# A change to a kernel

A Trainium2 kernel in raw Bass. Each change is traced through the code before it is run; then its result is given, and at the end why.

## The inputs

From the reference program:

~~~python
kernel_name = 'mk_vit_tower_cls_d2_tok_img512_r4_559c61'
~~~

The reference program's inputs, by name, type and shape:

~~~text
x: float32 [8, 32, 32, 29]
cls_tok: float32 [1, 1, 128]
L0_tok_W: float32 [29, 128]
L0_attn_Wq: float32 [128, 512]
L0_attn_Wk: float32 [128, 512]
L0_attn_Wv: float32 [128, 1024]
L0_attn_Wo: float32 [1024, 128]
L0_attn_bo: float32 [128]
L0_attn_gamma: float32 [128]
L0_attn_beta: float32 [128]
L0_ffn_W_q: float32 [128, 1024]
L0_ffn_keys: float32 [8, 64, 2, 64]
L0_ffn_down_embed: float32 [16384, 128]
L0_ffn_up_embed: float32 [16384, 128]
L1_attn_kernel: float32 [3, 128, 128]
L1_ffn_r_w1: float32 [128, 32]
L1_ffn_r_b1: float32 [32]
L1_ffn_r_w2: float32 [32, 3]
L1_ffn_r_b2: float32 [3]
L1_ffn_wq0: float32 [128, 128]
L1_ffn_wk0: float32 [128, 128]
L1_ffn_wv0: float32 [128, 128]
L1_ffn_wo0: float32 [128, 128]
L1_ffn_wq1: float32 [128, 128]
L1_ffn_wk1: float32 [128, 64]
L1_ffn_wv1: float32 [128, 64]
L1_ffn_wo1: float32 [128, 128]
L1_ffn_wq2: float32 [128, 128]
L1_ffn_wk2: float32 [128, 16]
L1_ffn_wv2: float32 [128, 16]
L1_ffn_wo2: float32 [128, 128]
~~~

## The kernel

This version passes the check below. Parts that the changes do not touch are left out, as marked.

~~~python
import math
from contextlib import ExitStack
import numpy as np
import concourse.bass as bass
from concourse import mybir
FP32 = mybir.dt.float32
I32 = mybir.dt.int32
ALU = mybir.AluOpType
ACT = mybir.ActivationFunctionType
AX = mybir.AxisListType.X
ds = bass.ds
B = 8
SEQ = 1025
F = 29
D = 128
H0, K0 = 8, 64
NE_HEADS, NKEYS, DKEY, TOPK = 8, 64, 64, 16
H1, K1 = 8, 16
KV_OPTS = (8, 4, 1)
RH = D // 4
T = 114
NT = 9
SP = T * NT
CH = 342
NC = SP // CH
LAST = SEQ - (NT - 1) * T
BANK = 512
RUN = [TOPK // (i + 1) for i in range(TOPK)]
START = [sum(RUN[:i]) for i in range(TOPK)]
NCAND = sum(RUN)
SINGLES = next(i for i in range(TOPK) if RUN[i] == 1)
REMOVED = -3.0e38
TH = NT * NE_HEADS
UNITS = H0 * NT
CHUNKS = H0 * NC
RANK0 = 2048
LN_EPS = 1e-5
POST_EPS = 1e-6
MASKED = -1.0e9
def vit_kernel(nc, x, cls_tok, W, Wq, Wk, Wv, Wo, bo, gamma, beta, W_q, keys, down, up, qkv,
               r_w1, r_b1, r_w2, r_b2, wq, wk, wv, wo, pe, out):
    ctx = ExitStack()
    with ctx:
        def sb(name, shape, dt=FP32):
            return ctx.enter_context(nc.sbuf_tensor(name, shape, dt))
        def signal(name):
            return ctx.enter_context(nc.semaphore(name))
        ps = ctx.enter_context(nc.psum_tensor("ps", [128, 8 * BANK], FP32))
        def banks(first, n, p, w):
            return ps[0:p, first * BANK:(first + n) * BANK].rearrange("p (n w) -> p n w", n=n)[:, :, 0:w]
        ident = sb("ident", [128, 128])
        sum_row = sb("sum_row", [128, 128])
        ones_row = sb("ones_row", [128, 1])
        ones1 = sb("ones1", [1, 128])
        rank_i = sb("rank_i", [T, NT], I32)
        rank = sb("rank", [T, NT])
        base = sb("base", [T, NT, D])
        w_tok = sb("w_tok", [F, D])
        w_q0 = sb("w_q0", [D, H0 * K0])
        w_k0 = sb("w_k0", [D, H0 * K0])
        w_v0 = sb("w_v0", [D, H0 * D])
        w_o0 = sb("w_o0", [D, H0, D])
        bo_t = sb("bo_t", [T, D])
        gamma_t = sb("gamma_t", [T, D])
        beta_t = sb("beta_t", [T, D])
        w_sim = sb("w_sim", [D, 2 * NE_HEADS * NKEYS])
# ... lines 67 to 73 left out
        QKV = 640
# ... lines 75 to 81 left out
        xn = sb("xn", [T, NT, D])
        xnT = sb("xnT", [D, SP])
        y = sb("y", [T, NT, D])
        stats = sb("stats", [T, NT, 6])
        mv = sb("mv", [T, NT, 2])
        rst = sb("rst", [T, 4, NT])
        big = sb("big", [128, 17424])
        ring = sb("ring", [T, 3, SP])
        mring = sb("mring", [T, 3, SP])
        small = sb("small", [128, 64])
        rowmax = sb("rowmax", [T, UNITS])
        rowsum = sb("rowsum", [T, UNITS])
        rrec = sb("rrec", [T, UNITS])
        stage = sb("stage", [128, 2048])
        pt = sb("pt", [T, 2, NT * CH])
        oT = sb("oT", [D, 2, CH])
        qT = big[:, 0:4 * SP].rearrange("p (n s) -> p n s", n=4)
        kT = big[:, 4 * SP:8 * SP].rearrange("p (n s) -> p n s", n=4)
        v0 = big[0:T, 8 * SP:8 * SP + NT * H0 * D].rearrange("p (t n) -> p t n", t=NT)
        NTOP = NT * 2 * NE_HEADS * TOPK
        o = 0
        top = big[0:T, o:o + NTOP].rearrange("p (t s h k) -> p t s h k", t=NT, s=2, h=NE_HEADS)
        o += NTOP
        cand = big[0:T, o:o + TH * NCAND].rearrange("p (g c) -> p g c", g=TH)
        o += TH * NCAND
# ... lines 107 to 143 left out
        xT_ps = signal("xT_ps")
        xT_ready = signal("xT_ready")
        tok_ready = signal("tok_ready")
        xn_ready = signal("xn_ready")
        xnT_ps = signal("xnT_ps")
        xnT_ready = signal("xnT_ready")
        NPROJ = 8 + NT
        proj_ready = signal("proj_ready")
        proj_act = signal("proj_act")
        proj_dve = signal("proj_dve")
        score_ps = signal("score_ps")
        score_sb = signal("score_sb")
        fill_ready = signal("fill_ready")
        masked = signal("masked")
        prob_ready = signal("prob_ready")
        probT_ps = signal("probT_ps")
        probT_sb = signal("probT_sb")
        pv_done = signal("pv_done")
        oT_ready = signal("oT_ready")
        oproj_done = signal("oproj_done")
        y_added = signal("y_added")
        sim_ps = signal("sim_ps")
        sim_read = signal("sim_read")
# ... lines 167 to 206 left out
        PAIRS = 2 * NC * NT * 2
# ... lines 208 to 219 left out
        NLOAD = [0]
        block = ctx.enter_context(nc.Block())
        def end_round(eng, go):
            eng.drain().then_inc(arrived, 1)
            eng.wait_ge(go, 1)
            eng.sem_clear(go)
        @block.sync
        def _(sp):
            def load(dst, src):
                NLOAD[0] += 16
                sp.dma_start(dst, src).then_inc(loaded, 16)
            sp.dma_start(base[:], pe.rearrange("(t p) d -> p t d", p=T)).then_inc(cls_loaded, 16)
            load(w_tok[:], W)
            load(w_q0[:], Wq)
            load(w_k0[:], Wk)
            load(w_v0[:], Wv)
            load(w_o0[:], Wo.rearrange("(h d) n -> d h n", h=H0))
            for t, v in ((bo_t, bo), (gamma_t, gamma), (beta_t, beta)):
                load(t[:], bass.AP(v.tensor, 0, [[0, T], [1, D]]))
            for s in range(2):
                load(big[:, 0:1024].rearrange("p (h s d) -> p h s d", h=NE_HEADS, s=2)[:, :, s, :],
# ... lines 241 to 268 left out
            with sp.Fori(0, B) as b:
                xb = xs[ds(b, 1), :, :].rearrange("b s f -> (b s) f")
                sp.dma_start(xin[1:T, 0, :], xb[0:T - 1, :]).then_inc(x_loaded, 16)
                sp.dma_start(xin[:, 1:NT - 1, :], xb[T - 1:T * (NT - 1) - 1, :]
                             .rearrange("(t p) f -> p t f", p=T)).then_inc(x_loaded, 16)
                sp.dma_start(xin[0:LAST, NT - 1, :], xb[T * (NT - 1) - 1:SEQ - 1, :]).then_inc(x_loaded, 16)
                sp.wait_ge(round_done, 1)
                ob = out[ds(b, 1), :, :].rearrange("b s d -> (b s) d")
                sp.dma_start(ob[0:T * (NT - 1), :].rearrange("(t p) d -> p t d", p=T),
                             y[:, 0:NT - 1, :]).then_inc(stored, 16)
                sp.dma_start(ob[T * (NT - 1):SEQ, :], y[0:LAST, NT - 1, :]).then_inc(stored, 16)
                sp.wait_ge(stored, 32)
                sp.wait_ge(arrived, 4)
# ... lines 282 to 284 left out
        NL = NLOAD[0]
        @block.gpsimd
        def _(pool):
# ... lines 288 to 292 left out
            nc.gpsimd.memset(ones1[:], 1.0)
            nc.gpsimd.memset(mring[:], 0.0).then_inc(pool_setup, 1)
            pool.wait_ge(pool_setup, 1)
            nc.gpsimd.affine_select(out=ident[:], in_=ident[:], compare_op=ALU.not_equal, fill=1.0,
                                    base=0, pattern=[[-1, 128]], channel_multiplier=1)
            nc.gpsimd.affine_select(out=sum_row[:].rearrange("p (j c) -> p j c", c=32),
                                    in_=sum_row[:].rearrange("p (j c) -> p j c", c=32),
                                    compare_op=ALU.not_equal, fill=1.0, base=-K1,
                                    pattern=[[-32, 4], [0, 32]], channel_multiplier=1)
            nc.gpsimd.iota(rank_i[:], pattern=[[-T, NT]], base=RANK0,
                           channel_multiplier=-1).then_inc(pool_setup, 1)
            with pool.Fori(0, B) as b:
                for u in range(UNITS):
                    pool.wait_ge(score_sb, u + 1)
                    if u >= 3:
                        pool.wait_ge(probT_ps, u - 2)
                    nc.gpsimd.tensor_scalar(mring[:, u % 3, 0:SEQ], ring[:, u % 3, 0:SEQ], 0.0,
                                            MASKED * math.sqrt(K0), ALU.is_equal,
                                            ALU.mult).then_inc(fill_ready, 1)
                for k in range(2):
                    pool.wait_ge(rs_part, k + 1)
                    nc.gpsimd.partition_all_reduce(small[0:T, 4 + k:5 + k], small[0:T, 2 + k:3 + k], T,
                                                   bass.bass_isa.ReduceOp.max).then_inc(rs_all, 1)
                end_round(pool, go_pool)
        @block.scalar
        def _(act):
            def copy(dst, src):
                return nc.scalar.activation(dst, src, ACT.Copy)
            with act.Fori(0, B) as b:
                def normed_T(k):
                    act.wait_ge(xnT_ps, k + 1)
                    copy(xnT[:].rearrange("p (c w) -> p c w", c=NC), banks(0, 3, D, CH)).then_inc(xnT_ready, 1)
                act.wait_ge(xT_ps, 1)
                copy(xinT[:].rearrange("p (c w) -> p c w", c=NC), banks(0, 3, F, CH)).then_inc(xT_ready, 1)
                normed_T(0)
                for i in range(0, NPROJ, 2):
                    act.wait_ge(proj_ready, i + 1)
                    if i < 8:
                        dst = (qT if i < 4 else kT)[:, i % 4, :].rearrange("p (c w) -> p c w", c=NC)
                        copy(dst, banks(0, 3, D, CH)).then_inc(proj_act, 1)
                    else:
                        copy(v0[:, i - 8, :], ps[0:T, 0:2 * BANK]).then_inc(proj_act, 1)
                for s in range(UNITS + 8):
                    if s < UNITS:
                        act.wait_ge(score_ps, s + 1)
                        if s >= 3:
                            act.wait_ge(masked, s - 2)
                        copy(ring[:, s % 3, :].rearrange("p (c w) -> p c w", c=NC),
                             banks(0, 3, T, CH)).then_inc(score_sb, 1)
                    u = s - 1
                    if 0 <= u < UNITS:
                        act.wait_ge(masked, u + 1)
                        nc.scalar.activation(mring[:, u % 3, 0:SEQ], mring[:, u % 3, 0:SEQ], ACT.Exp,
                                             bias=rowmax[:, u:u + 1], scale=-1.0,
                                             accum_out=rowsum[:, u:u + 1]).then_inc(prob_ready, 1)
                    c = (s - 7) // 3
                    if (s - 7) % 3 == 0 and 0 <= c < CHUNKS:
                        act.wait_ge(pv_done, c + 1)
                        if c >= 2:
                            act.wait_ge(oproj_done, c - 1)
                        copy(oT[:, c % 2, :], ps[:, 6 * BANK:6 * BANK + CH]).then_inc(oT_ready, 1)
                normed_T(1)
                act.wait_ge(hexp_ps, 1)
                nc.scalar.activation(hexp, ps[0:T, 6 * BANK:6 * BANK + NT * NCAND].rearrange(
                    "p (t c) -> p t c", t=NT), ACT.Gelu).then_inc(gelu_done, 1)
                act.wait_ge(logit_ready, 1)
                nc.scalar.activation(prob, prob, ACT.Exp).then_inc(cexp_done, 1)
                act.wait_ge(wexpT_ps, 1)
                copy(wexpT.rearrange("p (c w) -> p c w", c=NC), banks(0, 3, NCAND, CH)).then_inc(wexpT_sb, 1)
                normed_T(2)
                act.wait_ge(q1_ps, 1)
                nc.scalar.activation(q1T.rearrange("p (c w) -> p c w", c=NC), banks(0, 3, D, CH),
                                     ACT.Copy, scale=0.125).then_inc(q1_act, 1)
                for t in range(NT):
                    act.wait_ge(s1_max, t + 1)
                    if t >= 2:
                        act.wait_ge(p1T_ps, t - 1)
                    nc.scalar.activation(mring[:, t % 2, 0:SEQ], ps[0:T, 0:SEQ], ACT.Exp,
                                         bias=rowmax[:, t:t + 1], scale=1.0,
                                         accum_out=rowsum[:, t:t + 1]).then_inc(p1_ready, 1)
                normed_T(3)
                act.wait_ge(route_in, 1)
                nc.scalar.activation(small[0:1, 16:19], small[0:1, 13:16], ACT.Exp,
                                     accum_out=small[0:1, 19:20]).then_inc(route_exp, 1)
                for g in range(2):
                    act.wait_ge(q2_ps, 2 * g + 1)
                    nc.scalar.activation(q2T[:, g, :].rearrange("p (c w) -> p c w", c=NC),
                                         banks(0, 3, D, CH), ACT.Copy, scale=0.25).then_inc(q2_act, 1)
                n = 0
                for gc in range(2 * NC):
                    for kt in range(NT):
                        kk = LAST if kt == NT - 1 else T
                        for j in range(2):
                            act.wait_ge(s3_ps, n + 1)
                            if n >= 3:
                                act.wait_ge(pv3_pair, n - 2)
                            nc.scalar.activation(p2[0:kk, n % 3, :, :], banks(2 * (n % 3), 2, kk, CH),
                                                 ACT.Exp).then_inc(p3_ready, 1)
# ... lines 391 to 393 left out
        def _(dve):
# ... lines 395 to 407 left out
            with dve.Fori(0, B) as b:
                done = [0]
                def link(ins):
                    done[0] += 1
                    ins.then_inc(dve_seq, 1)
                    dve.wait_ge(dve_seq, done[0])
                def rstd_of(src, eps):
                    for t in range(NT):
                        last = nc.vector.bn_stats(stats[:, t, :], src[:, t, :])
                    link(last)
                    for t in range(NT):
                        last = nc.vector.bn_aggr(mv[:, t, :], stats[:, t, :])
                    link(last)
                    r, a, c, v = (rst[:, i, :] for i in range(4))
                    link(nc.vector.tensor_scalar_add(v, mv[:, :, 1], eps))
                    link(nc.vector.tensor_scalar(r.bitcast(I32), v.bitcast(I32), -0.5, 1597463007.0,
                                                 ALU.mult, ALU.add))
                    for _ in range(3):
                        link(nc.vector.tensor_tensor(a, r, r, ALU.mult))
                        link(nc.vector.scalar_tensor_tensor(c, a, -0.5, v, ALU.mult, ALU.mult))
                        link(nc.vector.scalar_tensor_tensor(r, c, 1.5, r, ALU.add, ALU.mult))
                def normalise(dst, src):
                    for t in range(NT):
                        last = nc.vector.tensor_scalar(dst[:, t, :], src[:, t, :], mv[:, t, 0:1],
                                                       rst[:, 0, t:t + 1], ALU.subtract, ALU.mult)
                    return last
                def over_tiles(v):
                    return v[:].rearrange("p (a n) -> p a n", a=1).broadcast_to([T, NT, D])
                def wide(v):
                    return v[:].rearrange("p (c j) d -> p c (j d)", c=NC)
                dve.wait_ge(tok_ready, 1)
                dve.wait_ge(cls_loaded, 32)
                link(nc.vector.tensor_tensor(wide(h), banks(3, 3, T, 3 * D), wide(base), ALU.add))
                rstd_of(h, LN_EPS)
                normalise(xn, h).then_inc(xn_ready, 1)
                dve.wait_ge(xn_ready, 1)
                nc.vector.tensor_tensor(y[:], xn[:], over_tiles(bo_t), ALU.add)
                for i in range(1, NPROJ, 2):
                    dve.wait_ge(proj_ready, i + 1)
                    if i < 8:
                        dst = (qT if i < 4 else kT)[:, i % 4, :].rearrange("p (c w) -> p c w", c=NC)
                        nc.vector.tensor_copy(dst, banks(3, 3, D, CH)).then_inc(proj_dve, 1)
                    else:
                        nc.vector.tensor_copy(v0[:, i - 8, :],
                                              ps[0:T, 3 * BANK:5 * BANK]).then_inc(proj_dve, 1)
                for s in range(UNITS + 11):
                    if s < UNITS:
                        dve.wait_ge(fill_ready, s + 1)
                        nc.vector.tensor_tensor_reduce(
                            out=mring[:, s % 3, 0:SEQ], in0=ring[:, s % 3, 0:SEQ], in1=mring[:, s % 3, 0:SEQ],
                            scale=-1.0 / math.sqrt(K0), scalar=3.0e38, op0=ALU.add, op1=ALU.min,
                            accum_out=rowmax[:, s:s + 1]).then_inc(masked, 1)
                    u = s - 2
                    if 0 <= u < UNITS:
                        c, j = u // 3, u % 3
                        dve.wait_ge(probT_ps, u + 1)
                        if j == 0 and c >= 2:
                            dve.wait_ge(pv_done, c - 1)
                        dst = pt[:, c % 2, :].rearrange("p (i k q) -> p i k q", i=NC, k=3)
                        nc.vector.tensor_copy(dst[:, :, :, T * j:T * (j + 1)],
                                              banks(3, 3, T, CH).rearrange("p i (k q) -> p i k q", k=3)
                                              ).then_inc(probT_sb, 1)
                    c = (s - 9) // 3
                    if (s - 9) % 3 == 0 and 0 <= c < CHUNKS:
                        link(nc.vector.reciprocal(rrec[:, 3 * c:3 * c + 3], rowsum[:, 3 * c:3 * c + 3]))
                        dve.wait_ge(oproj_done, c + 1)
                        for j in range(3):
                            t = (3 * c + j) % NT
                            last = nc.vector.scalar_tensor_tensor(
                                y[:, t, :], ps[0:T, 7 * BANK + j * D:7 * BANK + (j + 1) * D],
                                rrec[:, 3 * c + j:3 * c + j + 1], y[:, t, :], ALU.mult, ALU.add)
                        last.then_inc(y_added, 1)
                dve.wait_ge(y_added, CHUNKS)
                rstd_of(y, POST_EPS)
                link(normalise(y, y))
                link(nc.vector.tensor_tensor(y[:], y[:], over_tiles(gamma_t), ALU.mult))
                link(nc.vector.tensor_tensor(y[:], y[:], over_tiles(beta_t), ALU.add))
                link(nc.vector.tensor_tensor(h[:], h[:], y[:], ALU.add))
                rstd_of(h, LN_EPS)
# ... lines 487 to 521 left out
                nc.vector.tensor_tensor(prob, cand, cand[:, :, 0:1].broadcast_to([T, TH, NCAND]),
                                        ALU.subtract).then_inc(logit_ready, 1)
                dve.wait_ge(cexp_done, 1)
                link(nc.vector.scalar_tensor_tensor(prob, left, REMOVED, prob, ALU.is_equal, ALU.mult))
# ... lines 526 to 530 left out
                dve.wait_ge(gelu_done, 1)
                nc.vector.tensor_tensor(wexp, wexp, hexp, ALU.mult).then_inc(wexp_ready, 1)
                dve.wait_ge(eout_ps, 1)
                link(nc.vector.tensor_tensor(wide(h), banks(3, 3, T, 3 * D), wide(h), ALU.add))
                rstd_of(h, LN_EPS)
                normalise(xn, h).then_inc(xn_ready, 1)
                dve.wait_ge(q1_ps, 2)
                nc.vector.tensor_copy(k1T.rearrange("p (c w) -> p c w", c=NC), banks(3, 3, D, CH)).then_inc(q1_dve, 1)
                dve.wait_ge(q1_dve, 1)
                nc.vector.reduce_sum(small[:, 6:7], k1T[:, 0:SEQ], axis=AX).then_inc(ksum_ready, 1)
                dve.wait_ge(q1_ps, 3)
                nc.vector.tensor_copy(v1.rearrange("p (c j) d -> p c (j d)", c=NC),
                                      banks(0, 3, T, 3 * D)).then_inc(q1_dve, 1)
                dve.wait_ge(rs_ps, 1)
                rs, eq = small[0:T, 20:20 + NT], small[0:T, 30:30 + NT]
# ... lines 546 to 632 left out
                for g in range(2):
# ... lines 634 to 641 left out
                    nc.vector.tensor_reduce(mpad[:, g, :, :].rearrange("p t (j c) -> p t j c", c=32)[:, :, :, K1],
                                            m3[:, g, :, :, :].rearrange("p t c j -> p t j c"), axis=AX,
                                            op=ALU.max, negate=True).then_inc(m_ready, 1)
                for g in range(2):
                    dve.wait_ge(mT_ps, g + 1)
# ... lines 647 to 649 left out
                for n in range(2 * NC):
# ... lines 651 to 656 left out
                    nc.vector.tensor_tensor(o2T[:, g, CH * c:CH * (c + 1)], o2T[:, g, CH * c:CH * (c + 1)],
                                            stage[:, 0:CH], ALU.mult).then_inc(o3_norm, 1)
                dve.wait_ge(y2_ps, 1)
                nc.vector.tensor_tensor(wide(y), banks(0, 3, T, 3 * D), wide(h), ALU.add).then_inc(round_done, 1)
                end_round(dve, go_dve)
        @block.tensor
        def _(pe_):
            def mm(out_, lhsT, rhs, start=True, stop=True):
                return nc.tensor.matmul(out_, lhsT, rhs, start=start, stop=stop)
            pe_.wait_ge(pool_setup, 2)
# ... lines 667 to 681 left out
            with pe_.Fori(0, B) as b:
                def three_chunks(first, lhsT, rhs):
                    for c in range(NC):
                        last = mm(ps[0:lhsT.shape[1], (first + c) * BANK:(first + c) * BANK + CH], lhsT,
                                  rhs[:, CH * c:CH * (c + 1)])
                    return last
                def tokens_T(src, width):
                    for t in range(NT):
                        at = (t // 3) * BANK + (t % 3) * T
                        last = nc.tensor.transpose(ps[0:width, at:at + T], src[:, t, :], ident[0:T, 0:T])
                    return last
                def by_token(first, xT_, rhs):
                    for t in range(NT):
                        at = (first + t // 3) * BANK + (t % 3) * D
                        last = mm(ps[0:T, at:at + D], xT_[:, T * t:T * (t + 1)], rhs)
                    return last
                def normed_T(k):
                    pe_.wait_ge(xn_ready, k + 1)
                    tokens_T(xn, D).then_inc(xnT_ps, 1)
                    pe_.wait_ge(xnT_ready, k + 1)
                pe_.wait_ge(x_loaded, 48)
                tokens_T(xin, F).then_inc(xT_ps, 1)
                pe_.wait_ge(xT_ready, 1)
                by_token(3, xinT, w_tok[:]).then_inc(tok_ready, 1)
                normed_T(0)
                for i in range(NPROJ):
                    side = 3 * (i % 2)
                    if i >= 2:
                        s_, n_ = (proj_act, i // 2) if i % 2 == 0 else (proj_dve, i // 2)
                        pe_.wait_ge(s_, n_)
                    if i < 8:
                        w = (w_q0 if i < 4 else w_k0)[:, D * (i % 4):D * (i % 4 + 1)]
                        three_chunks(side, w, xnT).then_inc(proj_ready, 1)
                    else:
                        for n in range(2):
                            last = mm(ps[0:T, (side + n) * BANK:(side + n + 1) * BANK],
                                      xnT[:, T * (i - 8):T * (i - 7)], w_v0[:, n * BANK:(n + 1) * BANK])
                        last.then_inc(proj_ready, 1)
                pe_.wait_ge(proj_act, (NPROJ + 1) // 2)
                pe_.wait_ge(proj_dve, NPROJ // 2)
                for s in range(UNITS + 9):
                    if s < UNITS:
                        hh, t = s // NT, s % NT
                        r = slice(64 * (hh % 2), 64 * (hh % 2) + 64)
                        if s >= 1:
                            pe_.wait_ge(score_sb, s)
                        three_chunks(0, qT[r, hh // 2, T * t:T * (t + 1)], kT[r, hh // 2, :]).then_inc(score_ps, 1)
                    c, j = (s - 5) // 3, (s - 5) % 3
                    if 0 <= c < CHUNKS:
                        if j == 0:
                            pe_.wait_ge(probT_sb, 3 * c + 3)
                            if c >= 1:
                                pe_.wait_ge(oT_ready, c)
                        for kt in range(3 * j, 3 * j + 3):
                            last = mm(ps[:, 6 * BANK:6 * BANK + CH], v0[:, kt, D * (c // 3):D * (c // 3 + 1)],
                                      pt[:, c % 2, CH * kt:CH * (kt + 1)], start=(kt == 0), stop=(kt == NT - 1))
                        if j == 2:
                            last.then_inc(pv_done, 1)
                    c = (s - 8) // 3
                    if (s - 8) % 3 == 0 and 0 <= c < CHUNKS:
                        pe_.wait_ge(oT_ready, c + 1)
                        if c >= 1:
                            pe_.wait_ge(y_added, c)
                        for j in range(3):
                            last = mm(ps[0:T, 7 * BANK + j * D:7 * BANK + (j + 1) * D],
                                      oT[:, c % 2, T * j:T * (j + 1)], w_o0[:, c // 3, :])
                        last.then_inc(oproj_done, 1)
                    u = s - 2
                    if 0 <= u < UNITS:
                        pe_.wait_ge(prob_ready, u + 1)
                        if u >= 1:
                            pe_.wait_ge(probT_sb, u)
                        for kt in range(NT):
                            at = (3 + kt // 3) * BANK + (kt % 3) * T
                            last = nc.tensor.transpose(ps[0:T, at:at + T], mring[:, u % 3, T * kt:T * (kt + 1)],
                                                       ident[0:T, 0:T])
                        last.then_inc(probT_ps, 1)
                normed_T(1)
                for t in range(NT):
                    at = 6 * BANK + t * NCAND
                    last = mm(ps[0:T, at:at + NCAND], xnT[:, T * t:T * (t + 1)], w_down[:])
                last.then_inc(hexp_ps, 1)
                for t in range(NT):
                    if t >= 2:
# ... lines 766 to 774 left out
                normed_T(2)
                three_chunks(0, w_a1[:, 0, :], xnT).then_inc(q1_ps, 1)
                three_chunks(3, w_a1[:, 1, :], xnT).then_inc(q1_ps, 1)
                pe_.wait_ge(q1_act, 1)
                by_token(0, xnT, w_a1[:, 2, :]).then_inc(q1_ps, 1)
                pe_.wait_ge(ksum_ready, 1)
                for t in range(NT):
# ... lines 782 to 813 left out
                pe_.wait_ge(mean_ready, 1)
                mm(ps[0:RH, 6 * BANK:6 * BANK + 1], rw1[:], small[:, 9:10]).then_inc(r1_ps, 1)
                pe_.wait_ge(r1_ready, 1)
                mm(ps[0:1, 7 * BANK:7 * BANK + 3], small[0:RH, 10:11], rw2[:]).then_inc(r2_ps, 1)
                pe_.wait_ge(onehot, 1)
                mm(ps[:, 6 * BANK:6 * BANK + 3], ones1[:], small[0:1, 50:53]).then_inc(onehot_ps, 1)
                pe_.wait_ge(wsel_ready, 1)
                for g in range(2):
# ... lines 822 to 852 left out
                def values(n):
                    gc, kt, jj = n // (2 * NT), n // 2 % NT, n % 2
                    g = gc // NC
                    kk = LAST if kt == NT - 1 else T
                    pe_.wait_ge(p3_ready, n + 1)
                    if kt == 0 and jj == 0 and gc >= 1:
                        pe_.wait_ge(o3_sb, gc)
                    for i in range(2):
                        j = 2 * jj + i
                        last = mm(ps[32 * j:32 * j + 32, 6 * BANK:6 * BANK + CH], v2[0:kk, kt, 4 * g + j, :],
                                  p2[0:kk, n % 3, i, :], start=(kt == 0), stop=(kt == NT - 1))
                    last.then_inc(pv3_pair, 1)
                def sums(gc):
                    g, c = gc // NC, gc % NC
                    pe_.wait_ge(o3_sb, gc + 1)
                    if gc >= 1:
                        pe_.wait_ge(o3_norm, gc)
                    mm(ps[:, 7 * BANK:7 * BANK + CH], sum_row[:], o2T[:, g, CH * c:CH * (c + 1)]).then_inc(sum_ps, 1)
# ... lines 871 to 897 left out
_INS = ['x', 'cls_tok', 'L0_tok_W', 'L0_attn_Wq', 'L0_attn_Wk', 'L0_attn_Wv', 'L0_attn_Wo', 'L0_attn_bo',
# ... lines 899 to 902 left out
def position_table():
    position = np.arange(2 * (SEQ - 1), dtype=np.float32)[:, None]
    div_term = np.exp(np.arange(0, D, 2, dtype=np.float32) * (-math.log(10000.0) / D))
    pe = np.zeros((2 * (SEQ - 1), D), dtype=np.float32)
    pe[:, 0::2] = np.sin(position * div_term)
    pe[:, 1::2] = np.cos(position * div_term)
    table = np.zeros((SP, D), np.float32)
    table[1:SEQ] = pe[:SEQ - 1]
    return table
def kernel(**inputs):
# ... lines 913 to 916 left out
    for name in _INS + ['position_table']:
        a = position_table() if name == 'position_table' else np.ascontiguousarray(inputs[name])
        arrays[f"in_{name}"] = a
        aps[name] = nc.dram_tensor(f"in_{name}", a.shape, mybir.dt.from_np(a.dtype), kind="ExternalInput").ap()
    out = nc.dram_tensor("out", (B, SEQ, D), FP32, kind="ExternalOutput").ap()
    a = [aps[n] for n in _INS]
    last = a[19:]
# ... lines 924 to 928 left out
~~~

## The check

Each version is built for the chip and then run in the instruction-level simulator with its race detector on. The run must end, and the outputs must be finite and agree with the reference within bounds. A version can fail by a data race, a semaphore race, a deadlock, NaN or inf, wrong values, a read of memory that it has not written, or a refusal by the build. The simulator fills memory that was never written with NaN and refuses most reads of bytes that still belong to an earlier tile. The race detector takes semaphore waits and drains, with what follows from them, as order. Queue order serves between TensorE's matmuls and transposes, except in the row-tile case below; on another engine it does not order a compute instruction's write after an earlier compute instruction's read, whatever the distance. It also counts as data races, when nothing orders them, two engines on one PSUM bank and 32-partition quadrant, reads included; two matmuls from different row tiles of one tiling mode into one bank and quadrant; and two Pool instructions in which different Q7 cores both read or both write the same 16 partitions, the cores being counted from each operand's start partition. A wait on an engine's compute instruction covers its earlier compute instructions. Most reads of SBUF or PSUM bytes last written under another tensor's name are refused, padding included.

## Change 1, to the kernel above

~~~diff
--- before.py
+++ after.py
@@ -5,6 +5,7 @@
 from concourse import mybir
 FP32 = mybir.dt.float32
 I32 = mybir.dt.int32
+FR = mybir.dt.float32r
 ALU = mybir.AluOpType
 ACT = mybir.ActivationFunctionType
 AX = mybir.AxisListType.X
@@ -37,6 +38,28 @@
 LN_EPS = 1e-5
 POST_EPS = 1e-6
 MASKED = -1.0e9
+def lookahead_jobs():
+    jobs = [(-1, 0, kind, 0, c) for kind in "qkv" for c in range(NC)]
+    for s in range(UNITS + 9):
+        head, r = s // NT, s % NT
+        if s >= 8 and (s - 8) % 3 == 0 and (s - 8) // 3 < CHUNKS:
+            jobs.append((s, 0, "o", (s - 8) // 3 // NC, (s - 8) // 3))
+        if head + 1 < H0:
+            if r % 3 != 2:
+                n = 2 * (r // 3) + r % 3
+                jobs.append((s, 0, "qk"[n // 3], head + 1, n % 3))
+            if r in (5, 6, 7):
+                jobs.append((s, 1, "v", head + 1, r - 5))
+    return jobs
+JOBS = lookahead_jobs()
+def jobs_at(slot, place):
+    return [i for i, job in enumerate(JOBS) if job[:2] == (slot, place)]
+def splits_before(i):
+    return sum(job[2] != "o" for job in JOBS[:i])
+def splits_through(kind, head):
+    return splits_before(max(i for i, job in enumerate(JOBS) if job[2:4] == (kind, head))) + 1
+def job_bank(i):
+    return i % 8 if i < 3 * NC else 7
 def vit_kernel(nc, x, cls_tok, W, Wq, Wk, Wv, Wo, bo, gamma, beta, W_q, keys, down, up, qkv,
                r_w1, r_b1, r_w2, r_b2, wq, wk, wv, wo, pe, out):
     ctx = ExitStack()
@@ -56,8 +79,8 @@
         rank = sb("rank", [T, NT])
         base = sb("base", [T, NT, D])
         w_tok = sb("w_tok", [F, D])
-        w_q0 = sb("w_q0", [D, H0 * K0])
-        w_k0 = sb("w_k0", [D, H0 * K0])
+        w_q0 = sb("w_q0", [D, H0, 2 * K0])
+        w_k0 = sb("w_k0", [D, H0, 2 * K0])
         w_v0 = sb("w_v0", [D, H0 * D])
         w_o0 = sb("w_o0", [D, H0, D])
         bo_t = sb("bo_t", [T, D])
@@ -85,7 +108,6 @@
         stats = sb("stats", [T, NT, 6])
         mv = sb("mv", [T, NT, 2])
         rst = sb("rst", [T, 4, NT])
-        big = sb("big", [128, 17424])
         ring = sb("ring", [T, 3, SP])
         mring = sb("mring", [T, 3, SP])
         small = sb("small", [128, 64])
@@ -93,11 +115,23 @@
         rowsum = sb("rowsum", [T, UNITS])
         rrec = sb("rrec", [T, UNITS])
         stage = sb("stage", [128, 2048])
-        pt = sb("pt", [T, 2, NT * CH])
         oT = sb("oT", [D, 2, CH])
-        qT = big[:, 0:4 * SP].rearrange("p (n s) -> p n s", n=4)
-        kT = big[:, 4 * SP:8 * SP].rearrange("p (n s) -> p n s", n=4)
-        v0 = big[0:T, 8 * SP:8 * SP + NT * H0 * D].rearrange("p (t n) -> p t n", t=NT)
+        WIDE = 17424
+        arena_words = WIDE + 2 * NT * CH + 4
+        arena = nc.lookup_mloc(sb("arena", [128, arena_words])).addr
+        def place(name, word, shape, dt=FP32):
+            words = (math.prod(shape[1:]) + 7) // 8 * 8
+            assert word + words <= arena_words
+            return nc.alloc_sbuf_tensor_at(name, shape, dt, offset=arena + 4 * word), word + words
+        big, o = place("big", 0, [128, WIDE])
+        pt, o = place("pt", o, [T, 2, NT * CH])
+        q_parts, o = place("q_parts", 0, [128, 2, SP], FR)
+        k_high, o = place("k_high", o, [128, 2, SP], FR)
+        k_rest, o = place("k_rest", o, [128, 2, SP], FR)
+        v_high, o = place("v_high", o, [T, 2, NT, D], FR)
+        v_rest, o = place("v_rest", o, [T, 2, NT, D], FR)
+        pt_high, o = place("pt_high", o, [T, 2, NT * CH], FR)
+        pt_rest, o = place("pt_rest", o, [T, 2, NT * CH], FR)
         NTOP = NT * 2 * NE_HEADS * TOPK
         o = 0
         top = big[0:T, o:o + NTOP].rearrange("p (t s h k) -> p t s h k", t=NT, s=2, h=NE_HEADS)
@@ -147,16 +181,15 @@
         xn_ready = signal("xn_ready")
         xnT_ps = signal("xnT_ps")
         xnT_ready = signal("xnT_ready")
-        NPROJ = 8 + NT
-        proj_ready = signal("proj_ready")
-        proj_act = signal("proj_act")
-        proj_dve = signal("proj_dve")
+        job_ps = signal("job_ps")
+        high_done = signal("high_done")
+        rest_done = signal("rest_done")
         score_ps = signal("score_ps")
         score_sb = signal("score_sb")
-        fill_ready = signal("fill_ready")
         masked = signal("masked")
         prob_ready = signal("prob_ready")
         probT_ps = signal("probT_ps")
+        probT_high = signal("probT_high")
         probT_sb = signal("probT_sb")
         pv_done = signal("pv_done")
         oT_ready = signal("oT_ready")
@@ -230,8 +263,9 @@
                 sp.dma_start(dst, src).then_inc(loaded, 16)
             sp.dma_start(base[:], pe.rearrange("(t p) d -> p t d", p=T)).then_inc(cls_loaded, 16)
             load(w_tok[:], W)
-            load(w_q0[:], Wq)
-            load(w_k0[:], Wk)
+            for twice in range(2):
+                for dst, src in ((w_q0, Wq), (w_k0, Wk)):
+                    load(dst[:, :, K0 * twice:K0 * (twice + 1)], src.rearrange("m (h d) -> m h d", h=H0))
             load(w_v0[:], Wv)
             load(w_o0[:], Wo.rearrange("(h d) n -> d h n", h=H0))
             for t, v in ((bo_t, bo), (gamma_t, gamma), (beta_t, beta)):
@@ -302,13 +336,6 @@
             nc.gpsimd.iota(rank_i[:], pattern=[[-T, NT]], base=RANK0,
                            channel_multiplier=-1).then_inc(pool_setup, 1)
             with pool.Fori(0, B) as b:
-                for u in range(UNITS):
-                    pool.wait_ge(score_sb, u + 1)
-                    if u >= 3:
-                        pool.wait_ge(probT_ps, u - 2)
-                    nc.gpsimd.tensor_scalar(mring[:, u % 3, 0:SEQ], ring[:, u % 3, 0:SEQ], 0.0,
-                                            MASKED * math.sqrt(K0), ALU.is_equal,
-                                            ALU.mult).then_inc(fill_ready, 1)
                 for k in range(2):
                     pool.wait_ge(rs_part, k + 1)
                     nc.gpsimd.partition_all_reduce(small[0:T, 4 + k:5 + k], small[0:T, 2 + k:3 + k], T,
@@ -325,20 +352,28 @@
                 act.wait_ge(xT_ps, 1)
                 copy(xinT[:].rearrange("p (c w) -> p c w", c=NC), banks(0, 3, F, CH)).then_inc(xT_ready, 1)
                 normed_T(0)
-                for i in range(0, NPROJ, 2):
-                    act.wait_ge(proj_ready, i + 1)
-                    if i < 8:
-                        dst = (qT if i < 4 else kT)[:, i % 4, :].rearrange("p (c w) -> p c w", c=NC)
-                        copy(dst, banks(0, 3, D, CH)).then_inc(proj_act, 1)
+                def high_part(i):
+                    _, _, kind, head, c = JOBS[i]
+                    act.wait_ge(job_ps, splits_before(i) + 1)
+                    bank = ps[:, job_bank(i) * BANK:(job_bank(i) + 1) * BANK]
+                    if kind == "v":
+                        copy(v_high[:, head % 2, 3 * c:3 * c + 3, :].rearrange("p t d -> p (t d)"),
+                             bank[0:T, 0:3 * D]).then_inc(high_done, 1)
                     else:
-                        copy(v0[:, i - 8, :], ps[0:T, 0:2 * BANK]).then_inc(proj_act, 1)
-                for s in range(UNITS + 8):
+                        dst = q_parts if kind == "q" else k_high
+                        copy(dst[:, head % 2, CH * c:CH * (c + 1)], bank[:, 0:CH]).then_inc(high_done, 1)
+                for i in jobs_at(-1, 0):
+                    high_part(i)
+                for s in range(UNITS + 9):
                     if s < UNITS:
                         act.wait_ge(score_ps, s + 1)
                         if s >= 3:
                             act.wait_ge(masked, s - 2)
                         copy(ring[:, s % 3, :].rearrange("p (c w) -> p c w", c=NC),
                              banks(0, 3, T, CH)).then_inc(score_sb, 1)
+                    for i in jobs_at(s, 0):
+                        if JOBS[i][2] != "o":
+                            high_part(i)
                     u = s - 1
                     if 0 <= u < UNITS:
                         act.wait_ge(masked, u + 1)
@@ -351,6 +386,17 @@
                         if c >= 2:
                             act.wait_ge(oproj_done, c - 1)
                         copy(oT[:, c % 2, :], ps[:, 6 * BANK:6 * BANK + CH]).then_inc(oT_ready, 1)
+                    u = s - 2
+                    if 0 <= u < UNITS:
+                        c, j = u // 3, u % 3
+                        act.wait_ge(probT_ps, u + 1)
+                        if j == 0 and c >= 2:
+                            act.wait_ge(pv_done, c - 1)
+                        dst = pt_high[:, c % 2, :].rearrange("p (i k q) -> p i k q", i=NC, k=3)
+                        copy(dst[:, :, :, T * j:T * (j + 1)],
+                             banks(3, 3, T, CH).rearrange("p i (k q) -> p i k q", k=3)).then_inc(probT_high, 1)
+                    for i in jobs_at(s, 1):
+                        high_part(i)
                 normed_T(1)
                 act.wait_ge(hexp_ps, 1)
                 nc.scalar.activation(hexp, ps[0:T, 6 * BANK:6 * BANK + NT * NCAND].rearrange(
@@ -442,33 +488,49 @@
                 normalise(xn, h).then_inc(xn_ready, 1)
                 dve.wait_ge(xn_ready, 1)
                 nc.vector.tensor_tensor(y[:], xn[:], over_tiles(bo_t), ALU.add)
-                for i in range(1, NPROJ, 2):
-                    dve.wait_ge(proj_ready, i + 1)
-                    if i < 8:
-                        dst = (qT if i < 4 else kT)[:, i % 4, :].rearrange("p (c w) -> p c w", c=NC)
-                        nc.vector.tensor_copy(dst, banks(3, 3, D, CH)).then_inc(proj_dve, 1)
+                def rest(i):
+                    _, _, kind, head, c = JOBS[i]
+                    dve.wait_ge(high_done, splits_before(i) + 1)
+                    bank = ps[:, job_bank(i) * BANK:(job_bank(i) + 1) * BANK]
+                    if kind == "v":
+                        src = v_high[:, head % 2, 3 * c:3 * c + 3, :].rearrange("p t d -> p (t d)")
+                        dst = v_rest[:, head % 2, 3 * c:3 * c + 3, :].rearrange("p t d -> p (t d)")
+                        whole = bank[0:T, 0:3 * D]
                     else:
-                        nc.vector.tensor_copy(v0[:, i - 8, :],
-                                              ps[0:T, 3 * BANK:5 * BANK]).then_inc(proj_dve, 1)
-                for s in range(UNITS + 11):
+                        part = slice(CH * c, CH * (c + 1))
+                        rows = slice(K0, 2 * K0) if kind == "q" else slice(0, 2 * K0)
+                        src = (q_parts if kind == "q" else k_high)[rows, head % 2, part]
+                        dst = (q_parts if kind == "q" else k_rest)[rows, head % 2, part]
+                        whole = bank[rows, 0:CH]
+                    nc.vector.tensor_tensor(dst, whole, src.bitcast(FP32), ALU.subtract).then_inc(rest_done, 1)
+                for i in jobs_at(-1, 0):
+                    rest(i)
+                for s in range(UNITS + 9):
                     if s < UNITS:
-                        dve.wait_ge(fill_ready, s + 1)
+                        dve.wait_ge(score_sb, s + 1)
+                        if s >= 3:
+                            dve.wait_ge(probT_ps, s - 2)
+                        link(nc.vector.tensor_scalar(mring[:, s % 3, 0:SEQ], ring[:, s % 3, 0:SEQ], 0.0,
+                                                     MASKED * math.sqrt(K0), ALU.is_equal, ALU.mult))
                         nc.vector.tensor_tensor_reduce(
                             out=mring[:, s % 3, 0:SEQ], in0=ring[:, s % 3, 0:SEQ], in1=mring[:, s % 3, 0:SEQ],
                             scale=-1.0 / math.sqrt(K0), scalar=3.0e38, op0=ALU.add, op1=ALU.min,
                             accum_out=rowmax[:, s:s + 1]).then_inc(masked, 1)
+                    for i in jobs_at(s, 0):
+                        if JOBS[i][2] != "o":
+                            rest(i)
                     u = s - 2
                     if 0 <= u < UNITS:
                         c, j = u // 3, u % 3
-                        dve.wait_ge(probT_ps, u + 1)
-                        if j == 0 and c >= 2:
-                            dve.wait_ge(pv_done, c - 1)
-                        dst = pt[:, c % 2, :].rearrange("p (i k q) -> p i k q", i=NC, k=3)
-                        nc.vector.tensor_copy(dst[:, :, :, T * j:T * (j + 1)],
-                                              banks(3, 3, T, CH).rearrange("p i (k q) -> p i k q", k=3)
-                                              ).then_inc(probT_sb, 1)
-                    c = (s - 9) // 3
-                    if (s - 9) % 3 == 0 and 0 <= c < CHUNKS:
+                        dve.wait_ge(probT_high, u + 1)
+                        part = (slice(0, T), slice(None), slice(None), slice(T * j, T * (j + 1)))
+                        high = pt_high[:, c % 2, :].bitcast(FP32).rearrange("p (i k q) -> p i k q", i=NC, k=3)
+                        dst = pt_rest[:, c % 2, :].rearrange("p (i k q) -> p i k q", i=NC, k=3)
+                        nc.vector.tensor_tensor(dst[part],
+                                                banks(3, 3, T, CH).rearrange("p i (k q) -> p i k q", k=3),
+                                                high[part], ALU.subtract).then_inc(probT_sb, 1)
+                    c = (s - 8) // 3
+                    if (s - 8) % 3 == 0 and 0 <= c < CHUNKS:
                         link(nc.vector.reciprocal(rrec[:, 3 * c:3 * c + 3], rowsum[:, 3 * c:3 * c + 3]))
                         dve.wait_ge(oproj_done, c + 1)
                         for j in range(3):
@@ -477,6 +539,8 @@
                                 y[:, t, :], ps[0:T, 7 * BANK + j * D:7 * BANK + (j + 1) * D],
                                 rrec[:, 3 * c + j:3 * c + j + 1], y[:, t, :], ALU.mult, ALU.add)
                         last.then_inc(y_added, 1)
+                    for i in jobs_at(s, 1):
+                        rest(i)
                 dve.wait_ge(y_added, CHUNKS)
                 rstd_of(y, POST_EPS)
                 link(normalise(y, y))
@@ -704,48 +768,61 @@
                 pe_.wait_ge(xT_ready, 1)
                 by_token(3, xinT, w_tok[:]).then_inc(tok_ready, 1)
                 normed_T(0)
-                for i in range(NPROJ):
-                    side = 3 * (i % 2)
-                    if i >= 2:
-                        s_, n_ = (proj_act, i // 2) if i % 2 == 0 else (proj_dve, i // 2)
-                        pe_.wait_ge(s_, n_)
-                    if i < 8:
-                        w = (w_q0 if i < 4 else w_k0)[:, D * (i % 4):D * (i % 4 + 1)]
-                        three_chunks(side, w, xnT).then_inc(proj_ready, 1)
-                    else:
-                        for n in range(2):
-                            last = mm(ps[0:T, (side + n) * BANK:(side + n + 1) * BANK],
-                                      xnT[:, T * (i - 8):T * (i - 7)], w_v0[:, n * BANK:(n + 1) * BANK])
-                        last.then_inc(proj_ready, 1)
-                pe_.wait_ge(proj_act, (NPROJ + 1) // 2)
-                pe_.wait_ge(proj_dve, NPROJ // 2)
+                def job(i):
+                    _, _, kind, head, c = JOBS[i]
+                    if kind == "o":
+                        pe_.wait_ge(oT_ready, c + 1)
+                    before = i - 8 if i < 3 * NC else i - 1
+                    if before >= 0:
+                        if JOBS[before][2] == "o":
+                            pe_.wait_ge(y_added, JOBS[before][4] + 1)
+                        else:
+                            pe_.wait_ge(rest_done, splits_before(before) + 1)
+                    bank = ps[:, job_bank(i) * BANK:(job_bank(i) + 1) * BANK]
+                    for j in range(3 if kind in "ov" else 0):
+                        dst = bank[0:T, j * D:(j + 1) * D]
+                        if kind == "v":
+                            t = 3 * c + j
+                            last = mm(dst, xnT[:, T * t:T * (t + 1)], w_v0[:, D * head:D * (head + 1)])
+                        else:
+                            last = mm(dst, oT[:, c % 2, T * j:T * (j + 1)], w_o0[:, head, :])
+                    if kind in "qk":
+                        w = w_q0 if kind == "q" else w_k0
+                        last = mm(bank[:, 0:CH], w[:, head, :], xnT[:, CH * c:CH * (c + 1)])
+                    last.then_inc(oproj_done if kind == "o" else job_ps, 1)
+                for i in jobs_at(-1, 0):
+                    job(i)
+                pe_.wait_ge(rest_done, 3 * NC)
                 for s in range(UNITS + 9):
                     if s < UNITS:
-                        hh, t = s // NT, s % NT
-                        r = slice(64 * (hh % 2), 64 * (hh % 2) + 64)
+                        head, t = s // NT, s % NT
                         if s >= 1:
                             pe_.wait_ge(score_sb, s)
-                        three_chunks(0, qT[r, hh // 2, T * t:T * (t + 1)], kT[r, hh // 2, :]).then_inc(score_ps, 1)
+                        if t == 0 and head:
+                            pe_.wait_ge(rest_done, splits_through("k", head))
+                        for n, k_part in enumerate((k_high, k_rest)):
+                            for c in range(NC):
+                                last = mm(ps[0:T, c * BANK:c * BANK + CH], q_parts[:, head % 2, T * t:T * (t + 1)],
+                                          k_part[:, head % 2, CH * c:CH * (c + 1)], start=(n == 0), stop=(n == 1))
+                        last.then_inc(score_ps, 1)
+                    for i in jobs_at(s, 0):
+                        job(i)
                     c, j = (s - 5) // 3, (s - 5) % 3
                     if 0 <= c < CHUNKS:
                         if j == 0:
                             pe_.wait_ge(probT_sb, 3 * c + 3)
                             if c >= 1:
                                 pe_.wait_ge(oT_ready, c)
+                            if c % NC == 0:
+                                pe_.wait_ge(rest_done, splits_through("v", c // NC))
+                        par = (c // NC) % 2
                         for kt in range(3 * j, 3 * j + 3):
-                            last = mm(ps[:, 6 * BANK:6 * BANK + CH], v0[:, kt, D * (c // 3):D * (c // 3 + 1)],
-                                      pt[:, c % 2, CH * kt:CH * (kt + 1)], start=(kt == 0), stop=(kt == NT - 1))
+                            for n, (vp, pp) in enumerate(((v_high, pt_high), (v_high, pt_rest), (v_rest, pt_high))):
+                                last = mm(ps[:, 6 * BANK:6 * BANK + CH], vp[:, par, kt, :],
+                                          pp[:, c % 2, CH * kt:CH * (kt + 1)], start=(kt == 0 and n == 0),
+                                          stop=(kt == NT - 1 and n == 2))
                         if j == 2:
                             last.then_inc(pv_done, 1)
-                    c = (s - 8) // 3
-                    if (s - 8) % 3 == 0 and 0 <= c < CHUNKS:
-                        pe_.wait_ge(oT_ready, c + 1)
-                        if c >= 1:
-                            pe_.wait_ge(y_added, c)
-                        for j in range(3):
-                            last = mm(ps[0:T, 7 * BANK + j * D:7 * BANK + (j + 1) * D],
-                                      oT[:, c % 2, T * j:T * (j + 1)], w_o0[:, c // 3, :])
-                        last.then_inc(oproj_done, 1)
                     u = s - 2
                     if 0 <= u < UNITS:
                         pe_.wait_ge(prob_ready, u + 1)
@@ -756,6 +833,8 @@
                             last = nc.tensor.transpose(ps[0:T, at:at + T], mring[:, u % 3, T * kt:T * (kt + 1)],
                                                        ident[0:T, 0:T])
                         last.then_inc(probT_ps, 1)
+                    for i in jobs_at(s, 1):
+                        job(i)
                 normed_T(1)
                 for t in range(NT):
                     at = 6 * BANK + t * NCAND
~~~

### Trace

1. The diff, hunk by hunk.
- `FR = mybir.dt.float32r` and a static job list `JOBS`, with `job_bank`, `splits_before` and `splits_through`.
- `w_q0`/`w_k0` become `[D, 8, 128]`. `big` and `pt` become tensors placed in `arena`, together with `q_parts`, `k_high`, `k_rest`, `v_high`, `v_rest`, `pt_high` and `pt_rest`.
- `proj_*` and `fill_ready` go; `job_ps`, `high_done`, `rest_done` and `probT_high` come.
- SP loads each of Wq and Wk twice. Pool loses its mask loop.
- ACT gains `high_part` and the `pt_high` copies. DVE gains `rest`, the mask and the `pt_rest` subtraction, and handles chunk c at slot 3c+8.
- PE gains `job`, six score matmuls per unit and three PV matmuls per key tile; the output projection goes through `job`.

2. Constants. SP=1026, CH=342, NC=3, UNITS=72, CHUNKS=24. Jobs 0..8 at slot -1 are q0..q2, k0..k2, v0..v2 of head 0. For head+1, r=0,1,3 give q chunks 0,1,2; r=4,6,7 give k chunks; r=5,6,7 give v chunks at place 1. The "o" jobs sit at s=8,11,...,77, where s%3=2, so none shares a place with a q or k job. Slots run 0..80, so the last "o" (77), the last oT copy (76) and the last probT (73) all fit.

3. Arena words. Each q/k tensor takes 2052, rounded to 2056, ending at 2056, 4112 and 6168. Each v tensor takes 2304, ending at 8472 and 10776. Each pt part takes 6156, rounded to 6160, ending at 16936 and 23096. `big` ends at 17424 and `pt` at 23584, which equals 17424+6156+4, so the assertion holds. SBUF grows by 1024 words for the weights plus a few. The total cannot be formed from the printed lines.

4. Do the overlaid names lose data or get read under the wrong name? The old qT, kT and v0 covered words 0..17423 every round, and the old `pt` was rewritten every round, so neither carries a value across attention. Attention reads only the new names. `q_parts` is written on 128 rows by ACT before DVE reads rows 64..127. `k_high` is whole before `k_rest`, and `pt_high` has all three j blocks before PV reads. The later views of `big` and `pt` are partly left out; of the printed ones, `k1T` and `q1T` are written whole before being read.

5. Is the score algebra right? The doubled weight gives q on rows 0..63 and again on 64..127. ACT rounds all 128 rows into `q_parts`; DVE then replaces rows 64..127 with `whole - high`. `k_high` and `k_rest` hold the same 64 values on both halves. The K=128 product with `k_high`, then with `k_rest`, sums all four terms. PV drops only rest times rest. The result stays near fp32.

6. Operand legality. The split writes have FR outputs in SBUF, from ACT Copy or DVE. The DVE subtraction has one PSUM input and one SBUF input, which the Trainium skill's PSUM page permits (at most one tensor from PSUM). Both start at partition 64 for q. Matmul operands are FR on both sides, with widths 114, 128 and 342, and the output is fp32 within one bank. The skill does not give further float32r limits.

7. The first nine jobs: can bank reuse collide? Jobs 0..7 take banks 0..7; job 8 takes bank 0 with `before`=0 and waits `rest_done >= 1`. DVE's rest 0 came after `high_done >= 1`, so both readers of bank 0 are finished. Banks 0..2 held xnT, released by `xnT_ready`; banks 3..5 held tokens, read by DVE before `xn_ready`. PE then waits `rest_done` 9 before score 0. Closed by `pe_.wait_ge(rest_done, 3 * NC)`.

8. Bank 7 afterwards. Job 9 (slot 0, q of head 1) has `before`=8 and waits `rest_done >= 9`. At slot 8 the "o" job comes first, then slot 9's q job waits `y_added >= 1`. Each job waits for its predecessor's last reader, and DVE reads only after ACT's high copy. The removed `y_added` wait is replaced by this chain.

9. Counter order. PE issues place 0 after the score and place 1 at the slot's end; ACT and DVE go through the same places in the same order. So `splits_before(i) + 1` is the matching value on `job_ps`, `high_done` and `rest_done`. For k of head 1 the last job is at slot 7, place 0, after every q job, so `splits_through("k", 1)` covers both.

10. Double buffers. At slot 9h, q of head h+1 overwrites the parity last read by scores of head h-1, which end at slot 9h-1. ACT writes after `job_ps` from a later PE instruction, and a wait covers earlier ones. For v, PV of head h-1 ends with chunk 3h-1 at slot 3(3h-1)+7 = 9h+4; the first v job is at 9h+5, place 1. One slot separates them, and the job's `job_ps` covers it.

11. Banks 3..5 and pt. PE transposes u, ACT copies high after `probT_ps`, DVE subtracts after `probT_high`, and PE's next transpose waits `probT_sb` u+1. ACT and DVE therefore never read these banks together. At j=0, ACT waits `pv_done >= c-1`, so chunk c-2 is consumed; DVE inherits that through `probT_high`. ACT's rewrite of `pt_high` also follows DVE's old read, via `probT_sb`, PV and `pv_done`.

12. The mask moved to DVE. At s=3 it waits `probT_ps >= 1`, so unit 0's transposes are over and ACT's exp before them. The linked write precedes the in-place `tensor_tensor_reduce`. `ring` is rewritten by ACT only after `masked` s-2. The zero padding column from Pool's memset is untouched, and Pool's setup is ordered through PE's `pool_setup` wait.

13. Deadlock? Middle trip, s=11: PE waits `score_sb` 11 (ACT slot 10), then "o" c=1 waits `oT_ready` 2 (ACT slot 10) and the predecessor job at slot 10 (DVE slot 10). PV c=2 waits `probT_sb` 9 (unit 8, DVE slot 10). The transpose of u=9 waits `prob_ready` 10 (ACT slot 10) and `probT_sb` 9. At slot 14, place 1, v waits `y_added` 3 from the same slot's "o". DVE reaches it after `probT_high` 13, which ACT supplies from `probT_ps` 13, issued before place 1. No cycle appears.

14. Reciprocal at slot 3c+8 needs rowsum 3c..3c+2; DVE has already waited `probT_high` for unit 3c+6 (or 72 at the tail), and that ACT copy follows those exps. The `y` updates have `link` waits between revisits, which come three chunks apart.

15. After attention, `dve.wait_ge(y_added, CHUNKS)` follows the last "o", itself after all PV reads, so DVE may overwrite the arena through `big`. ACT's later writes follow PE's `hexp_ps`. The semaphore reset and its list are left out; four names go and four come. `NL` is taken from `NLOAD` and follows the two extra loads.

16. Weighing. No fault was found on the printed lines. The riskiest new access is the v overwrite one slot after PV of head h-1; ACT's `act.wait_ge(job_ps, splits_before(i) + 1)` closes it. What remains is the left-out use of `big` and `pt`, and SBUF space. The forecast is a pass.

Verdict before the run: it passes the check (chance of passing: 77 in 100).

### Result

The version passed the check.

## Why change 1 passed

A near version deadlocked:

~~~text
DeadlockException: Deadlock detected!
simulate(): machine quiescent with 36 timeline(s) still parked — deadlock:
  core 0 I-1540: parked on SemWait { wait: SyncWait { sync_type: semaphore, id: 120, ant_name: Some("high_done"), wait_mode: sem_ge_imm, wait_value: Some(19), wait_reg: None }, receive_overhead_ns: 7 }
  core 0 I-239: parked on SemWait { wait: SyncWait { sync_type: semaphore, id: 148, ant_name: Some("rs_part"), wait_mode: sem_ge_imm, wait_value: Some(1), wait_reg: None }, receive_overhead_ns: 35 }
[cut]
~~~

From that version to this one:

~~~diff
--- before.py
+++ after.py
@@ -355,5 +355,5 @@
                 def high_part(i):
                     _, _, kind, head, c = JOBS[i]
-                    act.wait_ge(job_ps, i + 1)
+                    act.wait_ge(job_ps, splits_before(i) + 1)
                     bank = ps[:, job_bank(i) * BANK:(job_bank(i) + 1) * BANK]
                     if kind == "v":
@@ -506,5 +506,5 @@
                 for i in jobs_at(-1, 0):
                     rest(i)
-                for s in range(UNITS + 11):
+                for s in range(UNITS + 9):
                     if s < UNITS:
                         dve.wait_ge(score_sb, s + 1)
@@ -530,8 +530,6 @@
                                                 banks(3, 3, T, CH).rearrange("p i (k q) -> p i k q", k=3),
                                                 high[part], ALU.subtract).then_inc(probT_sb, 1)
-                    for i in jobs_at(s, 1):
-                        rest(i)
-                    c = (s - 9) // 3
-                    if (s - 9) % 3 == 0 and 0 <= c < CHUNKS:
+                    c = (s - 8) // 3
+                    if (s - 8) % 3 == 0 and 0 <= c < CHUNKS:
                         link(nc.vector.reciprocal(rrec[:, 3 * c:3 * c + 3], rowsum[:, 3 * c:3 * c + 3]))
                         dve.wait_ge(oproj_done, c + 1)
@@ -542,4 +540,6 @@
                                 rrec[:, 3 * c + j:3 * c + j + 1], y[:, t, :], ALU.mult, ALU.add)
                         last.then_inc(y_added, 1)
+                    for i in jobs_at(s, 1):
+                        rest(i)
                 dve.wait_ge(y_added, CHUNKS)
                 rstd_of(y, POST_EPS)
~~~

The riskiest place is the job chain, because "o" jobs signal `oproj_done` while every other job signals `job_ps`. Indices 0 to 17 are all splits, index 18 is the first "o" (slot 8), and index 19 is q of head 2 (slot 9). `act.wait_ge(job_ps, splits_before(i) + 1)` asks 19 for index 19, which PE's increment for that job supplies.

The near version asked `i + 1`, that is 20. The 20th increment belongs to job 20, which waits `rest_done` 19, and so DVE's `rest(19)`. DVE is parked on `high_done` 19, exactly as the message shows.

A second cycle meets at that same wait, so the message cannot separate the two. Job 19 also waits `y_added` 1. The near version made that update at slot 9, after `rest(19)`; `c = (s - 8) // 3` makes it at slot 8. Likewise at slot 14 the v job waits `y_added` 3, so `rest` at place 1 must follow the chunk's update; the moved loop ensures this (that case alone: not run).

Pool's `rs_part` wait is only downstream. All of this is the code's own semaphore arithmetic.

The trace in hindsight. Steps 8, 9 and 13 decided it. Step 9 states the matching `splits_before(i) + 1` count, and step 13 names the `y_added` 3 dependency within slot 14; step 8 covers job 19's `y_added` 1.

Step 6 is false where it says "Matmul operands are FR on both sides": that holds for the score and PV products, while the matmuls in `job` use `w_q0`, `w_k0`, `w_v0`, `xnT`, `oT` and `w_o0`, all declared with the FP32 default.

The pass settles the doubts left on unprinted lines: SBUF space (step 3), later reads of `big` and `pt` (step 4) and the semaphore reset (step 15), as far as the check covers them. It shows nothing about the chip.

To carry over. When one job list signals two semaphores, check that each wait counts only the jobs that increment its semaphore, and that each engine performs a release before it waits on work that needs that release.
